# A change to a kernel

A Trainium2 kernel in raw Bass. Each change is traced through the code before it is run; then its result is given, and at the end why.

## The inputs

The reference program's inputs, by name, type and shape:

~~~text
L0_attn_hidden_states: float32 [2, 2048, 256]
L0_attn_Wq: float32 [256, 256]
L0_attn_bq: float32 [256]
L0_attn_Wqa: float32 [256, 16]
L0_attn_bqa: float32 [16]
L0_attn_Wk: float32 [256, 256]
L0_attn_bk: float32 [256]
L0_attn_Wka: float32 [256, 16]
L0_attn_bka: float32 [16]
L0_attn_Wt: float32 [256, 256]
L0_attn_bt: float32 [256]
L0_ffn_norm_weight: float32 [256]
L0_ffn_router_w: float32 [8, 256]
L0_ffn_sw1: float32 [256, 1024]
L0_ffn_sb1: float32 [1024]
L0_ffn_sw2: float32 [1024, 256]
L0_ffn_sb2: float32 [256]
L0_ffn_ew1: float32 [8, 256, 1024]
L0_ffn_eb1: float32 [8, 1024]
L0_ffn_ew2: float32 [8, 1024, 256]
L0_ffn_eb2: float32 [8, 256]
~~~

## The kernel

This version passes the check below. Parts that the changes do not touch are left out, as marked.

~~~python
from contextlib import ExitStack
import numpy as np
import concourse.bass as bass
from concourse import mybir
ALU = mybir.AluOpType
ACT = mybir.ActivationFunctionType
F32 = mybir.dt.float32
F32R = mybir.dt.float32r
I32 = mybir.dt.int32
U32 = mybir.dt.uint32
X = mybir.AxisListType.X
P = 128
D, KD = 256, 2
H, MH = 1024, 8
E = 8
NH = 16
B, S = 2, 2048
T = B * S
NT = T // P
CH = 4
NC = NT // CH
ROWS = {"S": 4, "A": 4, "B": 2, "C": 1}
PATTERN = "ABACABACABCABACABACABCABABC"
NA, NBT, NCT = (PATTERN.count(k) for k in "ABC")
SLOTS = NA + NBT + NCT
# ... lines 26 to 34 stand in the diff
SCALE = float(D // NH) ** -0.5
C_ID, C_TRI, C_ONE = 0, P, 2 * P
C_EYE = 3 * P
C_HM = C_EYE + KD * D
C_IOTA = C_HM + KD * NH
C_SCAN = C_IOTA + NT * E
# ... lines 41 to 49 stand in the diff
A_WQA = 5 * KD * D
A_WKA = A_WQA + KD * 32
A_BQ = A_WKA + KD * 32
# ... lines 53 to 57 left out
def build(nc, x, consts, attn, norm, bt, wpack, b1pack, b2pack, out):
    with ExitStack() as ctx:
        def sb(name, shape, dt=F32):
            return ctx.enter_context(nc.sbuf_tensor(name, shape, dt))
        def ps(name, shape):
# ... lines 63 to 76 stand in the diff
        pq = sb("pq", [P, B, KD])
        pk = sb("pk", [P, B, KD])
        small = sb("small", [P, B, 8])
        mrow = sb("mrow", [1, B, 32])
        top = sb("top", [P, 8, NT])
# ... lines 82 to 87 left out
        offs = sb("offs", [P, 3, E])
        edge = sb("edge", [P, 2, E])
        lift = sb("lift", [P, 2, E])
        half_u, whole_u, over = sb("half_u", [P, E]), sb("whole_u", [P, E]), sb("over", [P, E])
# ... lines 92 to 105 stand in the diff
        prob = flat[:, 0:B * 512].rearrange("p (b n) -> p b n", b=B)
        route = flat.rearrange("p (r n) -> p r n", r=8)
        pr, pr2, ra, oh1, oh2, oh = (route[:, i, :].rearrange("p (t e) -> p t e", e=E) for i in range(6))
# ... lines 109 to 117 stand in the diff
            stats = early.enter_context(nc.sbuf_tensor("stats", [P, NT, 6], F32))
            ssum, sdif, sm2, mean, var, vare, rstd, nmr = (
                early.enter_context(nc.sbuf_tensor(name, [P, NT], F32))
                for name in ("ssum", "sdif", "sm2", "mean", "var", "vare", "rstd", "nmr"))
            gk = early.enter_context(nc.sbuf_tensor("gk", [P, KD, B, 32], F32))
            pool_sb = early.enter_context(nc.sbuf_tensor("pool_sb", [P, B, KD, NH], F32))
            dtmp = early.enter_context(nc.sbuf_tensor("dtmp", [P, B, KD, NH], F32))
        xhl = sb("xhl", [P, KD, 2, 512], F32R)
# ... lines 126 to 133 stand in the diff
        ident = cst[:, C_ID:C_ID + P]
        tri = cst[:, C_TRI:C_TRI + P]
        ones = cst[:, C_ONE:C_ONE + P]
        iota = cst[:, C_IOTA:C_IOTA + NT * E].rearrange("p (t e) -> p t e", e=E)
# ... lines 138 to 152 left out
        aq = spare[:, 1, 832:896].rearrange("p (k h) -> p k h", k=KD)
        bk_ = spare[:, 1, 896:1024].rearrange("p (b k h) -> p b k h", b=B, k=KD)
        crow, chi = xin[0:2, 0, 0, 0:D], xin[0:2, 0, 1, 0:D]
# ... lines 156 to 165 stand in the diff
        x_loaded = [sem(f"x_loaded{c}") for c in range(NC)]
        cst_loaded, att_loaded, bt_loaded = sem("cst_loaded"), sem("att_loaded"), sem("bt_loaded")
        raw_loaded = [sem("raw_loaded0"), sem("raw_loaded1")]
        b_loaded = [sem("b_loaded0"), sem("b_loaded1")]
        w_hi = [sem("w1_hi"), sem("w2_hi")]
        w_lo = [sem("w1_lo"), sem("w2_lo")]
# ... lines 172 to 182 stand in the diff
        xnT_ps, xnT_ready = sem("xnT_ps"), sem("xnT_ready")
        fold_ps, fold_sb = sem("fold_ps"), sem("fold_sb")
        rowmax_ready, rowmaxT_ps, headmax_ready = sem("rowmax_ready"), sem("rowmaxT_ps"), sem("headmax_ready")
        max_ps = sem("max_ps")
        score_ps, bias_ready, prob_ready = sem("score_ps"), sem("bias_ready"), sem("prob_ready")
        pooled_div, pooledT_ps = sem("pooled_div"), sem("pooledT_ps")
        rsum_ready, probT_ps, probT_ready = sem("rsum_ready"), sem("probT_ps"), sem("probT_ready")
        pooled_ps, pooled_sb = sem("pooled_ps"), sem("pooled_sb")
        headed_ps, headed_sb = sem("headed_ps"), sem("headed_sb")
        mix_ready, m_ps, m_ready, crow_ready = sem("mix_ready"), sem("m_ps"), sem("m_ready"), sem("crow_ready")
        proj_ps, x1_ready = sem("proj_ps"), sem("x1_ready")
        var2_ready, zscale_ready = sem("var2_ready"), sem("zscale_ready")
        z_even, z_odd, zT_ps, zT_ready = sem("z_even"), sem("z_odd"), sem("zT_ps"), sem("zT_ready")
        nmr2_ready = sem("nmr2_ready")
        logits_sb, lgT_ps = sem("logits_sb"), sem("lgT_ps")
        logits_ps, el_ready, onehot_ready = sem("logits_ps"), sem("el_ready"), sem("onehot_ready")
        rank_ps, routed = sem("rank_ps"), sem("routed")
        up_ps, hid_ready, down_done, out_done = sem("up_ps"), sem("hid_ready"), sem("down_done"), sem("out_done")
        blkT_ps = sem("blkT_ps")
        combined_half = sem("combined_half")
        token_rows = [sem(f"token_rows{r}") for r in range(RING)]
        combined, out_stored = sem("combined"), sem("out_stored")
        kinds = "S" * SA + PATTERN + "S" * SZ
        NG = len(kinds)
        nrow = [ROWS[k] for k in kinds]
        G0 = [sum(2 * r for r in nrow[:g]) for g in range(NG + 1)]
        Q0 = [sum(nrow[:g]) for g in range(NG + 1)]
        use = [min(max(g - SA + 1, 0), SLOTS + 1) for g in range(NG)]
        nth = [kinds[:g].count(kinds[g]) for g in range(NG)]
        slot_of = [nth[g] + {"A": 0, "B": NA, "C": NA + NBT}[kinds[g]] for g in range(SA, SA + SLOTS)]
        unit_of = [{"A": 4 * nth[g], "B": 4 * NA + 2 * nth[g], "C": 4 * NA + 2 * NBT + nth[g]}[kinds[g]]
# ... lines 214 to 219 stand in the diff
            def load_x(c):
                sp.dma_start(x_sb[:, c * CH:(c + 1) * CH, :],
                             x_rows[:, c * CH:(c + 1) * CH, :]).then_inc(x_loaded[c], 16)
            load_x(0)
            load_x(1)
            sp.dma_start(cst[:, :], consts).then_inc(cst_loaded, 16)
            load_x(2)
            load_x(3)
            sp.dma_start(att[:, :], attn).then_inc(att_loaded, 16)
            sp.dma_start(nw[:, :], norm).then_inc(att_loaded, 16)
            for c in range(4, NC):
                load_x(c)
            sp.dma_start(bt_bc[:, :], bt.to_broadcast([P, D])).then_inc(bt_loaded, 16)
            def matrix(u, h, e):
                if not (isinstance(u, int) and u == 0):
                    sp.wait_ge(w_lo[h], u)
                src = wpack[e] if isinstance(e, int) else wpack[bass.ds(e, 1)].rearrange("a p n -> (a p) n")
                sp.dma_start(raw[:, h, :], src[:, h * W2:(h + 1) * W2]).then_inc(raw_loaded[h], 16)
            def biases(u, e):
                if isinstance(e, int):
                    one, two = b1pack[e], b2pack[e:e + 1, :]
                else:
# ... lines 242 to 257 stand in the diff
                if t >= 4 * SA:
                    sp.wait_ge(out_done, Q0[SA + SLOTS] + t - 4 * SA + 2)
                sp.dma_start(out_rows[:, t:t + 2, :], x_sb[:, t:t + 2, :]).then_inc(out_stored, 16)
            def expert_id(j):
                return sp.value_load(eid[0:1, slot_of[j]:slot_of[j] + 1], min_val=0, max_val=E - 1)
            sp.wait_ge(routed, 1)
            e = expert_id(0)
# ... lines 265 to 281 stand in the diff
                matrix(u + 1, 0, e)
                matrix(u + 1, 1, e)
                sp.wait_ge(out_done, Q0[g])
# ... lines 285 to 295 stand in the diff
                store_rows(n)
# ... lines 297 to 308 stand in the diff
                nc.gpsimd.tensor_tensor(rstd[:, a:z], vare[:, a:z], half[:], ALU.pow).then_inc(rstd_ready, 1)
            for c in range(NC):
# ... lines 311 to 348 stand in the diff
            def turn_rows(q):
                pe.wait_ge(xn_even, q + 1)
                pe.wait_ge(xn_odd, q + 1)
# ... lines 352 to 393 left out
            def turn_max(i):
                pe.wait_ge(rowmax_ready, i + 1)
                nc.tensor.transpose(psD[0:1, i % B, 0:P], small[:, i % B, 1:2], ident).then_inc(rowmaxT_ps, 1)
# ... lines 397 to 442 left out
            def project(q):
# ... lines 444 to 450 left out
                for tt in range(2):
                    t = 2 * q + tt
                    dst = psU[:, proj_bank[q], tt * D:(tt + 1) * D]
# ... lines 454 to 539 left out
            router(1)
            def ranks():
                pe.wait_ge(onehot_ready, 1)
# ... lines 543 to 558 stand in the diff
                for j in range(2 * nrow[g]):
                    n = G0[g] + j
# ... lines 561 to 572 stand in the diff
                for q in range(nrow[g]):
                    n = Q0[g] + q
                    if n >= 2:
# ... lines 576 to 592 stand in the diff
                    last = nc.tensor.transpose(psU[:, r, i * P:(i + 1) * P], lgT[:, r, i * P:(i + 1) * P], ident)
                last.then_inc(lgT_ps, 1)
            pe.wait_ge(el_ready, 2)
            for g in range(NG):
# ... lines 597 to 606 stand in the diff
        def _(act):
            copy = ACT.Copy
            def rows_out(q):
                act.wait_ge(xnT_ps, q + 1)
                nc.scalar.activation(xT[:, :, q * 256:(q + 1) * 256],
                                     psT[:, q % 2, :].rearrange("p (k n) -> p k n", k=KD),
                                     copy).then_inc(xnT_ready, 1)
            for c in range(NC):
                act.wait_ge(nmr_ready, c + 1)
                for t in range(c * CH + 1, (c + 1) * CH, 2):
                    nc.scalar.activation(z_sb[:, t, :], x_sb[:, t, :], ACT.Identity, bias=nmr[:, t:t + 1],
                                         scale=rstd[:, t:t + 1]).then_inc(xn_odd, 1)
# ... lines 619 to 621 left out
            def split_hi(h, u, slot):
                act.wait_ge(raw_loaded[h], 16 * (u + 1))
                for half in (slice(0, W2 // 2), slice(W2 // 2, W2)):
                    nc.scalar.activation(whi[:, slot, half], raw[:, h, half], copy).then_inc(w_hi[h], 1)
# ... lines 626 to 630 left out
            def probs_out(i):
                act.wait_ge(probT_ps, i + 1)
                nc.scalar.activation(eT[:, i % B].rearrange("p i g h -> p (i g h)"), psU[:, 2 + i % B, :],
                                     copy).then_inc(probT_ready, 1)
            def pooled_out(i):
                b = i % B
                act.wait_ge(rsum_ready, i + 1)
                nc.scalar.activation(pooled[:, b, :], psD[:, b, C_POOL:C_POOL + D], copy,
                                     scale=small[:, b, 6:7]).then_inc(pooled_div, 1)
            def mix_out(b):
                act.wait_ge(m_ps, b + 1)
                nc.scalar.activation(mt[:, b].rearrange("p k n -> p (k n)"), psU[:, b, :], copy).then_inc(m_ready, 1)
            def z_out(q):
                act.wait_ge(zT_ps, q + 1)
                for k in range(KD):
                    last = nc.scalar.activation(xT[:, k, q * 256:(q + 1) * 256], psT[:, q % 2, k * 256:(k + 1) * 256],
                                                copy, scale=nw[:, k:k + 1])
                last.then_inc(zT_ready, 1)
            def logits_out(r):
                act.wait_ge(logits_ps, r + 1)
                nc.scalar.activation(lgT[:, r, :], psD[:, r, :], copy).then_inc(logits_sb, 1)
# ... lines 652 to 668 left out
            for c in range(NC):
# ... lines 670 to 672 left out
                for t in range(c * CH + 1, (c + 1) * CH, 2):
                    nc.scalar.activation(z_sb[:, t, :], x_sb[:, t, :], ACT.Identity, bias=nmr[:, t:t + 1],
                                         scale=zscale[:, t:t + 1]).then_inc(z_odd, 1)
                z_out(2 * c)
                z_out(2 * c + 1)
                if c == NC // 2:
# ... lines 679 to 692 stand in the diff
                    if n >= 4:
# ... lines 694 to 704 stand in the diff
            for r in range(2):
                act.wait_ge(lgT_ps, r + 1)
                nc.scalar.activation(
                    pr[:, r * 16:(r + 1) * 16, :].rearrange("p (g i) e -> p i g e", g=4),
                    psU[:, r, :].rearrange("p (i g e) -> p i g e", i=4, g=4)[:, :, :, 0:E],
# ... lines 710 to 717 stand in the diff
                    nc.scalar.activation(tot[:], psD[:, 1, NT * E:2 * NT * E].rearrange("p (t e) -> p e t", e=E),
                                         copy).then_inc(rank_read, 1)
                if g + 1 < NG and use[g + 1] > use[g]:
                    u = use[g + 1]
                    act.wait_ge(down_done, Q0[g])
# ... lines 723 to 725 left out
        def _(dve):
            count = [0]
            def link(ins):
                count[0] += 1
                ins.then_inc(dve_step, 1)
                dve.wait_ge(dve_step, count[0])
            V = nc.vector
            def moments(c, rms, ready):
# ... lines 734 to 746 left out
                V.scalar_tensor_tensor(vare[:, a:z], vare[:, a:z], EPS_RMS, var[:, a:z],
                                       ALU.mult, ALU.add).then_inc(ready, 1)
            def normalise(c):
                dve.wait_ge(rstd_ready, c + 1)
                a, z = c * CH, (c + 1) * CH
                V.scalar_tensor_tensor(nmr[:, a:z], mean[:, a:z], -1.0, rstd[:, a:z],
                                       ALU.mult, ALU.mult).then_inc(nmr_ready, 1)
                for t in range(a, z, 2):
                    V.tensor_scalar(z_sb[:, t, :], x_sb[:, t, :], mean[:, t:t + 1], rstd[:, t:t + 1],
                                    ALU.subtract, ALU.mult).then_inc(xn_even, 1)
            def row_max(i):
                dve.wait_ge(score_ps, i + 1)
                V.tensor_reduce(small[:, i % B, 1:2], psU[:, i % B, :], X, ALU.max).then_inc(rowmax_ready, 1)
# ... lines 760 to 842 left out
            def project_chunk(c):
                for q in (2 * c, 2 * c + 1):
                    dve.wait_ge(proj_ps, q + 1)
                    pair = x_sb[:, 2 * q:2 * q + 2, :]
# ... lines 847 to 853 left out
            def normalise_chunk(c):
                dve.wait_ge(zscale_ready, c + 1)
                a, z = c * CH, (c + 1) * CH
                V.scalar_tensor_tensor(nmr[:, a:z], mean[:, a:z], -1.0, zscale[:, a:z],
                                       ALU.mult, ALU.mult).then_inc(nmr2_ready, 1)
                for t in range(a, z, 2):
                    V.tensor_scalar(z_sb[:, t, :], x_sb[:, t, :], mean[:, t:t + 1], zscale[:, t:t + 1],
                                    ALU.subtract, ALU.mult).then_inc(z_even, 1)
# ... lines 862 to 896 left out
            for c in range(4, NC + 1):
                if c < NC:
                    project_chunk(c)
                normalise_chunk(c - 1)
# ... lines 901 to 909 stand in the diff
                    n = G0[g] + j
                    part = slice(j * 512, (j + 1) * 512)
                    dve.wait_ge(hid_ready, n + 1)
                    if nrow[g] < 4:
                        V.tensor_copy(hhi[:, part], hid[:, n % 4, :]).then_inc(hhi_ready, 1)
                        dve.wait_ge(hhi_ready, casts[g] + j + 1)
                    V.tensor_tensor(hlo[:, part], hid[:, n % 4, :], hhi[:, part].bitcast(F32),
                                    ALU.subtract).then_inc(hlo_ready, 1)
# ... lines 918 to 933 stand in the diff
                    V.tensor_tensor(row, acc[:, 0, :], b2[:, u % 2, :], ALU.add).then_inc(half_added, 1)
                dve.wait_ge(half_added, n + 1)
                V.tensor_tensor(row, acc[:, 1, :], row, ALU.add).then_inc(out_done, 1)
            def half_lo(h, u, n):
                half = slice(n * W2 // 2, (n + 1) * W2 // 2)
                slot = (2 * u + h) % 3
# ... lines 940 to 943 left out
            def finish(g):
                u = use[g] + 1
                fresh = g + 1 < NG and use[g + 1] == u
                if g + 1 < NG:
                    turned_lo(g + 1)
                if nrow[g] == 4:
                    out_rows_of(g, 0)
                    if fresh:
                        half_lo(0, u, 0)
                    out_rows_of(g, 1)
                    if fresh:
                        half_lo(0, u, 1)
                    out_rows_of(g, 2)
                    if fresh:
                        half_lo(1, u, 0)
                        half_lo(1, u, 1)
                    out_rows_of(g, 3)
                else:
                    half_lo(0, u, 0)
                    half_lo(0, u, 1)
                    for q in range(nrow[g]):
                        out_rows_of(g, q)
                    half_lo(1, u, 0)
                    half_lo(1, u, 1)
# ... lines 968 to 1043 left out
            def experts_of_slots():
                rho = cst[:, C_RHO:C_RHO + SLOTS * E].rearrange("p (n e) -> p n e", e=E)
                first = 0
                for row, skip in ((0, 0), (1, NA), (2, NA + NBT)):
                    n = SLOTS - skip
                    last = V.tensor_tensor(bcmp[:, first:first + n, :], rho[:, skip:, :],
                                           ends[:, row:row + 1, :].to_broadcast([P, n, E]), ALU.is_ge)
                    first += n
                link(last)
                nB, nC = NBT + NCT, NCT
                four, two, one = slots[:, 0:SLOTS], slots[:, SLOTS:SLOTS + nB], slots[:, SLOTS + nB:SLOTS + nB + nC]
                more, most = slots[:, SLOTS + nB + nC:SLOTS + 2 * nB + nC], slots[:, SLOTS + 2 * nB + nC:SLOTS + 2 * nB + 2 * nC]
                link(V.tensor_reduce(slots[:, 0:first], bcmp, X, ALU.add))
                V.tensor_scalar(more, two, -float(E), None, ALU.add)
                link(V.tensor_scalar(most, one, -float(E), None, ALU.add))
                V.scalar_tensor_tensor(more, four[:, NA:], float(E), more, ALU.is_ge, ALU.mult)
                link(V.scalar_tensor_tensor(most, two[:, NBT:], float(E), most, ALU.is_ge, ALU.mult))
                link(V.tensor_tensor(four[:, NA:], four[:, NA:], more, ALU.add))
# ... lines 1062 to 1076 stand in the diff
                r = n % RING
                dve.wait_ge(token_rows[r], 32 * (n // RING + 1))
                for k in range(2):
                    for i in range(2):
# ... lines 1081 to 1115 stand in the diff
    c[:, C_ID:C_ID + P] = np.eye(P)
    c[:, C_TRI:C_TRI + P] = p[:, None] < p[None, :]
    c[:, C_ONE:C_ONE + P] = 1
# ... lines 1119 to 1121 left out
    c[:, C_IOTA:C_IOTA + NT * E] = np.tile(np.arange(E), NT)
    c[:, C_SCAN:C_SCAN + E * NT] = np.tile(np.arange(NT) > 0, E)
    c[:, C_THR:C_THR + E * MAXU] = np.tile(np.arange(MAXU) * P, E)
# ... lines 1125 to 1133 stand in the diff
    return np.ascontiguousarray(m.reshape(KD, P, -1).transpose(1, 0, 2).reshape(P, -1))
def kernel(**inputs):
    import concourse.bacc as bacc
    from concourse.bass_utils import run_bass_kernel_spmd
    a = {k: np.asarray(v) for k, v in inputs.items()}
    A, F = "L0_attn_", "L0_ffn_"
# ... lines 1140 to 1170 left out
~~~

## The check

Each version is built for the chip and then run in the instruction-level simulator with its race detector on. The run must end, and the outputs must be finite and agree with the reference within bounds. A version can fail by a data race, a semaphore race, a deadlock, NaN or inf, wrong values, a read of memory that it has not written, or a refusal by the build. The simulator fills memory that was never written with NaN and refuses most reads of bytes that still belong to an earlier tile. The race detector takes semaphore waits and drains, with what follows from them, as order. Queue order serves between TensorE's matmuls and transposes, except in the row-tile case below; on another engine it does not order a compute instruction's write after an earlier compute instruction's read, whatever the distance. It also counts as data races, when nothing orders them, two engines on one PSUM bank and 32-partition quadrant, reads included; two matmuls from different row tiles of one tiling mode into one bank and quadrant; and two Pool instructions in which different Q7 cores both read or both write the same 16 partitions, the cores being counted from each operand's start partition. A wait on an engine's compute instruction covers its earlier compute instructions. Most reads of SBUF or PSUM bytes last written under another tensor's name are refused, padding included.

## Change 1, to the kernel above

~~~diff
--- before.py
+++ after.py
@@ -26,9 +26,12 @@
 UNITS = 4 * NA + 2 * NBT + NCT
 ROW_B, ROW_C, ROW_END = 4 * NA * P, (4 * NA + 2 * NBT) * P, UNITS * P
 SH = NT // 4
-SA = 6
+SA = 5
 SZ = SH - SA
-DZ = D + 1
+FIND = 2
+CW = 72
+NP = 2 * NT
+PAIRS = 8
 MAXU = T // P
 W2 = KD * H
 EPS_LN, EPS_RMS, EPS_W = 1e-5, 1e-8, 1e-6
@@ -41,9 +44,10 @@
 C_THR = C_SCAN + E * NT
 C_RHO = C_THR + E * MAXU
 C_CUM = C_RHO + SLOTS * E
-C_DEST = C_CUM + 3 * E
-C_SPARE = C_DEST + 2 * NT
-C_HILO = C_SPARE + 1
+C_LANE = C_CUM + 3 * E
+C_TILE = C_LANE + P
+C_ROW = C_TILE + NP
+C_HILO = C_ROW + 1
 C_ALL = C_HILO + 1
 A_WQ, A_WK, A_WT = 0, KD * D, 2 * KD * D
 A_WQT, A_WKT = 3 * KD * D, 4 * KD * D
@@ -63,14 +67,12 @@
             return ctx.enter_context(nc.psum_tensor(name, shape, F32))
         def sem(name):
             return ctx.enter_context(nc.semaphore(name))
-        xs = nc.dram_tensor("expert_in", [ROW_END, DZ], F32).ap()
+        zs = nc.dram_tensor("token_in", [T, D], F32).ap()
         ys = nc.dram_tensor("token_out", [2 * T, D], F32).ap()
         x_sb = sb("x_sb", [P, NT, D])
-        z_rows = sb("z_sb", [P, NT, DZ])
-        z_sb = z_rows[:, :, 0:D]
+        xT = sb("xT", [P, KD, T])
         cst = sb("cst", [P, C_ALL])
         nw = sb("nw", [P, KD])
-        zero = sb("zero", [P, DZ])
         half = sb("half", [P, CH])
         zscale = sb("zscale", [P, NT])
         dred = sb("dred", [P, B, KD])
@@ -92,14 +94,17 @@
         base = sb("base", [P, 4])
         slots = sb("slots", [P, SLOTS + 2 * NBT + 4 * NCT])
         eid = sb("eid", [P, SLOTS], I32)
-        idx = sb("idx", [P, UNITS], U32)
         pos = sb("pos", [P, 2, NT], U32)
+        dst = sb("dst", [P, CW], U32)
+        src = sb("src", [P, CW], U32)
         raw = sb("raw", [P, 2, W2])
         w = sb("w", [P, 3, 2, W2], F32R)
         whi, wlo = w[:, :, 0, :], w[:, :, 1, :]
         b1 = sb("b1", [P, 2, MH])
         b2 = sb("b2", [P, 2, D])
-        xin = sb("xin", [P, 2, 4, DZ])
+        with ExitStack() as routing:
+            lane_hot = routing.enter_context(nc.sbuf_tensor("lane_hot", [P, 2, PAIRS, P], F32R))
+        xin = sb("xin", [P, 2, 4, D])
         fold = sb("fold", [P, 2, B, KD, D])
         gt, mt = fold[:, 0], fold[:, 1]
         flat = fold[:].rearrange("p a b k d -> p (a b k d)")
@@ -109,9 +114,13 @@
         tot, inc = (route[:, i, :].rearrange("p (e t) -> p e t", e=E) for i in (6, 7))
         thr = route[:, 2, :].rearrange("p (e m) -> p e m", e=E)
         bcmp = flat[:, 0:(SLOTS + NBT + 2 * NCT) * E].rearrange("p (n e) -> p n e", e=E)
+        late = flat[:, 4 * NT * E:]
+        place = late[:, 0:2 * NP].rearrange("p (s n) -> p s n", s=2)
+        part = late[:, 2 * NP:4 * NP].bitcast(U32).rearrange("p (s n) -> p s n", s=2)
+        found = late[:, 4 * NP:4 * NP + 3 * CW].rearrange("p (s c) -> p s c", s=3)
         yo = flat[:, 0:4 * D].rearrange("p (r d) -> p r d", r=4)
         with ExitStack() as early:
-            xT = early.enter_context(nc.sbuf_tensor("xT", [P, KD, T], F32))
+            z_sb = early.enter_context(nc.sbuf_tensor("z_sb", [P, NT, D], F32))
             att = early.enter_context(nc.sbuf_tensor("att", [P, A_ALL], F32))
             cpair = early.enter_context(nc.sbuf_tensor("cpair", [2, B, D], F32R))
             one2 = early.enter_context(nc.sbuf_tensor("one2", [2, P], F32R))
@@ -126,8 +135,13 @@
         hid = sb("hid", [P, 4, 512])
         hhi = sb("hhi", [P, MH * 512], F32R)
         hlo = sb("hlo", [P, MH * 512], F32R)
-        RING = 6
-        ring = z_rows[:, 0:4 * RING, 0:D].rearrange("p (r k t) d -> p r k t d", k=2, t=2)
+        RING = 4
+        ring = [xT[:, r // 2, (r % 2) * 4 * D:(r % 2 + 1) * 4 * D].rearrange("p (k t d) -> p k t d", k=2, t=2)
+                for r in range(RING)]
+        spot = w[:, 2].rearrange("p s n -> p (s n)")
+        HOT = PAIRS * CW
+        value_hot = [spot[:, 2 * i * HOT:2 * (i + 1) * HOT].rearrange("p (n s c) -> p n s c", s=2, c=CW) for i in range(2)]
+        unit_hot = [spot[:, (4 + i) * HOT:(5 + i) * HOT].rearrange("p (n c) -> p n c", c=CW) for i in range(2)]
         psT = ps("psT", [P, 2, 512])
         psU = ps("psU", [P, 4, 512])
         psD = ps("psD", [P, 2, 512])
@@ -156,10 +170,10 @@
         lgT = flat[:, 0:1024].rearrange("p (r n) -> p r n", r=2)
         x_rows = x.rearrange("b (t p) d -> p (b t) d", p=P)
         out_rows = out.rearrange("b (t p) d -> p (b t) d", p=P)
-        xs_rows = xs.rearrange("(n p) d -> p n d", p=P)
+        zs_rows = zs.rearrange("(n p) d -> p n d", p=P)
         ys_rows = ys.rearrange("(k n p) d -> k p n d", k=2, p=P)
-        dest = cst[:, C_DEST:C_DEST + 2 * NT].bitcast(I32).rearrange("p (k t o) -> p k t o", k=2, o=1)
-        z_dest = z_rows[:, :, D:DZ].bitcast(I32)
+        lanes = cst[:, C_LANE:C_LANE + P].rearrange("p (o j) -> p o j", o=1)
+        tiles = cst[:, C_TILE:C_TILE + NP].rearrange("p (n o) -> p n o", o=1)
         C_POOL, C_HEAD = 0, D
         C_FOLD = C_HEAD + KD * NH
         C_MAX, C_SUM, C_SB = C_FOLD + KD * 32, C_FOLD + KD * 32 + 1, C_FOLD + KD * 32 + 2
@@ -172,11 +186,12 @@
         xhi_ready, xlo_ready = sem("xhi_ready"), sem("xlo_ready")
         hhi_ready, hlo_ready, rank_read = sem("hhi_ready"), sem("hlo_ready"), sem("rank_read")
         xin_loaded = [sem("xin_loaded0"), sem("xin_loaded1")]
+        z_stored = [sem(f"z_stored{i}") for i in range(3)]
+        unit_hot_ready, lane_hot_ready, value_hot_ready = sem("unit_hot_ready"), sem("lane_hot_ready"), sem("value_hot_ready")
+        found_ps = sem("found_ps")
         y_stored = [sem(f"y_stored{r}") for r in range(4)]
-        idx_ready, dest_ready = sem("idx_ready"), sem("dest_ready")
+        idx_ready = sem("idx_ready")
         half_added, bias_added = sem("half_added"), sem("bias_added")
-        z_scattered = [[sem(f"z_scattered{k}{h}") for h in range(2)] for k in range(2)]
-        zero_made, zero_filled = sem("zero_made"), sem("zero_filled")
         dve_step, pool_step = sem("dve_step"), sem("pool_step")
         var_ready, rstd_ready = sem("var_ready"), sem("rstd_ready")
         nmr_ready, xn_even, xn_odd = sem("nmr_ready"), sem("xn_even"), sem("xn_odd")
@@ -214,6 +229,7 @@
                    for g in range(SA, SA + SLOTS)]
         casts = [sum(2 * nrow[f] for f in range(g) if kinds[f] in "BC") for g in range(NG)]
         QX = Q0[SA + SLOTS] - Q0[SA]
+        rows_of_side = [sum(nrow[SA + i] for i in range(j + 1) if i % 2 == j % 2) for j in range(SLOTS)]
         block = ctx.enter_context(nc.Block())
         @block.sync
         def _(sp):
@@ -242,16 +258,14 @@
                     one, two = b1pack[bass.ds(e, 1)].rearrange("a p n -> (a p) n"), b2pack[bass.ds(e, 1), :]
                 sp.dma_start(b1[:, u % 2, :], one).then_inc(b_loaded[u % 2], 16)
                 sp.dma_start(b2[:, u % 2, :], two.to_broadcast([P, D])).then_inc(b_loaded[u % 2], 16)
-            def expert_rows(j):
-                n = nrow[SA + j]
-                xs_rows = xs[unit_of[j] * P:(unit_of[j] + n) * P, :].rearrange("(n p) d -> p n d", p=P)
-                sp.dma_start(xin[:, j % 2, 0:n, :], xs_rows).then_inc(xin_loaded[j % 2], 16)
             matrix(0, 0, E)
             matrix(0, 1, E)
             biases(0, E)
-            sp.wait_ge(zero_made, 1)
-            xs_zero = xs.rearrange("(n p) d -> p n d", p=P)
-            sp.dma_start(xs_zero, zero[:].rearrange("p (o d) -> p o d", o=1).to_broadcast([P, UNITS, DZ])).then_inc(zero_filled, 16)
+            for c in range(NC):
+                sp.wait_ge(z_even, 2 * (c + 1))
+                sp.wait_ge(z_odd, 2 * (c + 1))
+                sp.dma_start(zs_rows[:, c * CH:(c + 1) * CH, :],
+                             z_sb[:, c * CH:(c + 1) * CH, :]).then_inc(z_stored[0 if c < 2 else 1 if c < 4 else 2], 16)
             def store_rows(n):
                 t = 2 * n
                 sp.wait_ge(combined, 2 * n + 2)
@@ -265,17 +279,9 @@
             matrix(1, 0, e)
             matrix(1, 1, e)
             biases(1, e)
-            for k in range(2):
-                for h in range(2):
-                    sp.wait_ge(z_scattered[k][h], 16 * NT // 2)
-            expert_rows(0)
             for j in range(SLOTS):
                 g, u = SA + j, j + 1
                 if j + 1 < SLOTS:
-                    if j >= 1:
-                        sp.wait_ge(blkT_ps, g)
-                        sp.wait_ge(idx_ready, j)
-                    expert_rows(j + 1)
                     e = expert_id(j + 1)
                 else:
                     e = E
@@ -285,11 +291,12 @@
                 biases(u + 1, e)
             for r in range(4):
                 sp.wait_ge(y_stored[r], 16 * len(range(r, QX, 4)))
+            sp.wait_ge(xlo_ready, SA)
             for n in range(NT // 2):
                 if n >= RING:
                     sp.wait_ge(combined, 2 * (n - RING) + 2)
                 for k in range(2):
-                    sp.dma_start(ring[:, n % RING, k, :, :], ys_rows[k][:, 2 * n:2 * n + 2, :]).then_inc(token_rows[n % RING], 16)
+                    sp.dma_start(ring[n % RING][:, k, :, :], ys_rows[k][:, 2 * n:2 * n + 2, :]).then_inc(token_rows[n % RING], 16)
                 if n >= RING:
                     store_rows(n - RING)
             for n in range(NT // 2 - RING, NT // 2):
@@ -297,12 +304,8 @@
             sp.wait_ge(out_stored, 16 * NT // 2)
         @block.gpsimd
         def _(pool):
-            nc.gpsimd.memset(zero[:, 0:D], 0.0).then_inc(pool_step, 1)
             nc.gpsimd.memset(half[:], -0.5).then_inc(pool_step, 1)
-            pool.wait_ge(cst_loaded, 16)
-            pool.wait_ge(pool_step, 2)
-            nc.gpsimd.tensor_copy(zero[:, D:DZ].bitcast(I32), cst[:, C_SPARE:C_SPARE + 1].bitcast(I32)).then_inc(zero_made, 1)
-            nc.gpsimd.tensor_copy(z_dest, dest[:, 0]).then_inc(dest_ready, 1)
+            pool.wait_ge(pool_step, 1)
             for c in range(NC):
                 a, z = c * CH, (c + 1) * CH
                 pool.wait_ge(var_ready, c + 1)
@@ -311,38 +314,40 @@
                 a, z = c * CH, (c + 1) * CH
                 pool.wait_ge(var2_ready, c + 1)
                 nc.gpsimd.tensor_tensor(zscale[:, a:z], vare[:, a:z], half[:], ALU.pow).then_inc(zscale_ready, 1)
-            pool.wait_ge(zero_filled, 16)
-            pool.wait_ge(routed, 1)
-            pool.wait_ge(dest_ready, 1)
-            for k in range(2):
-                for t in range(NT):
-                    h, first = divmod(t, NT // 2)
-                    if k == 1 and first == 0:
-                        part = slice(t, t + NT // 2)
-                        pool.wait_ge(z_scattered[0][h], 16 * NT // 2)
-                        nc.gpsimd.tensor_copy(z_dest[:, part], dest[:, 1, part]).then_inc(dest_ready, 1)
-                        pool.wait_ge(dest_ready, 2 + h)
-                    nc.gpsimd.indirect_dma_start(
-                        xs, bass.IndirectOffsetOnAxis(pos[:, k, t:t + 1], 0), z_rows[:, t, :], None
-                    ).then_inc(z_scattered[k][h], 16)
-            def destinations(j):
-                n, y = nrow[SA + j], Q0[SA + j] - Q0[SA]
-                pool.wait_ge(xin_loaded[j % 2], 16 * (j // 2 + 1))
-                nc.gpsimd.tensor_copy(idx[:, y:y + n].rearrange("p (n o) -> p n o", o=1),
-                                      xin[:, j % 2, 0:n, D:DZ].bitcast(U32)).then_inc(idx_ready, 1)
-            destinations(0)
+            pool.wait_ge(b_loaded[0], 32)
+            for c in range(NC):
+                pool.wait_ge(z_even, 2 * (c + 1))
+                pool.wait_ge(z_odd, 2 * (c + 1))
+                rows = x_sb[:, c * CH:(c + 1) * CH, :]
+                nc.gpsimd.tensor_tensor(rows, rows, b2[:, 0:1, :].to_broadcast([P, CH, D]), ALU.add).then_inc(bias_added, 1)
+            def gather(j, q):
+                y = unit_of[j] + q
+                if j >= 2:
+                    pool.wait_ge(blkT_ps, j - 1)
+                nc.gpsimd.indirect_dma_start(
+                    xin[:, j % 2, q, :], None, zs, bass.IndirectOffsetOnAxis(src[:, y:y + 1], 0)
+                ).then_inc(xin_loaded[j % 2], 16)
+            def scatter(j, q):
+                n = Q0[SA + j] - Q0[SA] + q
+                y = unit_of[j] + q
+                pool.wait_ge(out_done, Q0[SA + j] + q + 1)
+                nc.gpsimd.indirect_dma_start(
+                    ys, bass.IndirectOffsetOnAxis(dst[:, y:y + 1], 0), yo[:, n % 4, :], None,
+                    bounds_check=2 * T - 1, oob_is_err=False
+                ).then_inc(y_stored[n % 4], 16)
+            for i in range(3):
+                pool.wait_ge(z_stored[i], (32, 32, 64)[i])
+            pool.wait_ge(idx_ready, 2)
+            for j in range(2):
+                for q in range(nrow[SA + j]):
+                    gather(j, q)
             for j in range(SLOTS):
-                g = SA + j
-                if j + 1 < SLOTS:
-                    destinations(j + 1)
-                pool.wait_ge(idx_ready, j + 1)
-                for q in range(nrow[g]):
-                    y = Q0[g] - Q0[SA] + q
-                    pool.wait_ge(out_done, Q0[g] + q + 1)
-                    nc.gpsimd.indirect_dma_start(
-                        ys, bass.IndirectOffsetOnAxis(idx[:, y:y + 1], 0), yo[:, y % 4, :], None,
-                        bounds_check=2 * T - 1, oob_is_err=False
-                    ).then_inc(y_stored[y % 4], 16)
+                n_in = nrow[SA + j + 2] if j + 2 < SLOTS else 0
+                for q in range(max(n_in, nrow[SA + j])):
+                    if q < n_in:
+                        gather(j + 2, q)
+                    if q < nrow[SA + j]:
+                        scatter(j, q)
         @block.tensor
         def _(pe):
             mm = nc.tensor.matmul
@@ -543,16 +548,22 @@
                 ohf = oh[:].rearrange("p t e -> p (t e)")
                 mm(psD[:, 1, 0:NT * E], tri, ohf, start=True, stop=True)
                 mm(psD[:, 1, NT * E:2 * NT * E], ones, ohf, start=True, stop=True).then_inc(rank_ps, 1)
-            def turn(g):
-                if kinds[g] != "S":
-                    j = g - SA
-                    pe.wait_ge(xin_loaded[j % 2], 16 * (j // 2 + 1))
-                for q in range(nrow[g]):
+            def turn(j):
+                pe.wait_ge(xin_loaded[j % 2], 16 * rows_of_side[j])
+                if j == 0:
+                    pe.wait_ge(idx_ready, 1)
+                for q in range(nrow[SA + j]):
                     for k in range(KD):
-                        src = z_sb[:, 4 * nth[g] + q, k * P:(k + 1) * P] if kinds[g] == "S" else \
-                            xin[:, (g - SA) % 2, q, k * P:(k + 1) * P]
-                        last = nc.tensor.transpose(psT[:, k, q * P:(q + 1) * P], src, ident)
+                        last = nc.tensor.transpose(psT[:, k, q * P:(q + 1) * P], xin[:, j % 2, q, k * P:(k + 1) * P], ident)
                 last.then_inc(blkT_ps, 1)
+            def find(i):
+                pe.wait_ge(lane_hot_ready, i + 1)
+                pe.wait_ge(value_hot_ready, i + 1)
+                for n in range(PAIRS):
+                    last = mm(psT[:, 0, 0:2 * CW], lane_hot[:, i % 2, n, :],
+                              value_hot[i % 2][:, n].rearrange("p s c -> p (s c)"),
+                              start=(i == 0 and n == 0), stop=(i == NP // PAIRS - 1 and n == PAIRS - 1))
+                last.then_inc(found_ps, 1)
             def up(g, slot):
                 pe.wait_ge(xlo_ready, g + 1)
                 rows, per = nrow[g] * P, 4 // nrow[g]
@@ -561,12 +572,12 @@
                     if n >= 4:
                         pe.wait_ge(hid_ready, n - 3)
                     for i in range(per):
-                        dst = psU[:, n % 4, i * rows:(i + 1) * rows]
+                        acc = psU[:, n % 4, i * rows:(i + 1) * rows]
                         for k in range(KD):
                             col = slice(k * H + (j * per + i) * P, k * H + (j * per + i + 1) * P)
-                            mm(dst, whi[:, slot, col], xhl[:, k, 0, 0:rows], start=(k == 0), stop=False)
-                            mm(dst, whi[:, slot, col], xhl[:, k, 1, 0:rows], start=False, stop=False)
-                            last = mm(dst, wlo[:, slot, col], xhl[:, k, 0, 0:rows], start=False, stop=(k == KD - 1))
+                            mm(acc, whi[:, slot, col], xhl[:, k, 0, 0:rows], start=(k == 0), stop=False)
+                            mm(acc, whi[:, slot, col], xhl[:, k, 1, 0:rows], start=False, stop=False)
+                            last = mm(acc, wlo[:, slot, col], xhl[:, k, 0, 0:rows], start=False, stop=(k == KD - 1))
                     last.then_inc(up_ps, 1)
             def down(g, slot):
                 rows = nrow[g] * P
@@ -576,17 +587,17 @@
                         pe.wait_ge(out_done, n - 1)
                     if n == 1:
                         pe.wait_ge(rank_read, 1)
-                    dst = psD[:, n % 2, :].rearrange("p (s n) -> p s n", s=2)
+                    acc = psD[:, n % 2, :].rearrange("p (s n) -> p s n", s=2)
                     for c in range(MH):
                         if q == 0 and c * rows % 512 == 0:
                             pe.wait_ge(hlo_ready, G0[g] + c * rows // 512 + 1)
                         part = slice(c * rows + q * P, c * rows + (q + 1) * P)
                         col = slice(c * D, (c + 1) * D)
-                        mm(dst, hhi[:, part], w[:, slot, :, col], start=(c == 0), stop=False)
-                        last = mm(dst[:, 1, :], hlo[:, part], whi[:, slot, col], start=False, stop=(c == MH - 1))
+                        mm(acc, hhi[:, part], w[:, slot, :, col], start=(c == 0), stop=False)
+                        last = mm(acc[:, 1, :], hlo[:, part], whi[:, slot, col], start=False, stop=(c == MH - 1))
                     last.then_inc(down_done, 1)
-            pe.wait_ge(zT_ready, NT // 2)
-            turn(0)
+                    if g == FIND:
+                        find(2 + q)
             for r in range(2):
                 pe.wait_ge(logits_sb, r + 1)
                 for i in range(4):
@@ -597,10 +608,16 @@
                 u = use[g]
                 pe.wait_ge(w_lo[0], u + 1)
                 up(g, 2 * u % 3)
-                if g + 1 < NG:
-                    turn(g + 1)
+                if 0 <= g + 1 - SA < SLOTS:
+                    turn(g + 1 - SA)
                 if g == 0:
                     ranks()
+                if g == FIND:
+                    find(0)
+                    find(1)
+                if g == FIND + 1:
+                    find(6)
+                    find(7)
                 pe.wait_ge(w_lo[1], u + 1)
                 down(g, (2 * u + 1) % 3)
         @block.scalar
@@ -679,14 +696,30 @@
                     logits_out(0)
             logits_out(1)
             def turned_hi(g):
-                act.wait_ge(blkT_ps, g + 1)
                 rows = nrow[g] * P
-                for k in range(KD):
-                    last = nc.scalar.activation(xhl[:, k, 0, 0:rows], psT[:, k, 0:rows], copy, scale=nw[:, k:k + 1])
+                if kinds[g] == "S":
+                    if g:
+                        act.wait_ge(up_ps, G0[g])
+                    else:
+                        act.wait_ge(z_stored[0], 32)
+                    t = nth[g] * rows
+                    for k in range(KD):
+                        last = nc.scalar.activation(xhl[:, k, 0, :], xT[:, k, t:t + rows], copy)
+                else:
+                    act.wait_ge(blkT_ps, g - SA + 1)
+                    for k in range(KD):
+                        last = nc.scalar.activation(xhl[:, k, 0, 0:rows], psT[:, k, 0:rows], copy, scale=nw[:, k:k + 1])
                 last.then_inc(xhi_ready, 1)
+            def row_values(i):
+                act.wait_ge(unit_hot_ready, i + 1)
+                nc.scalar.activation(value_hot[i % 2][:, :, 0, :], unit_hot[i % 2].bitcast(F32), copy,
+                                     scale=cst[:, C_ROW:C_ROW + 1]).then_inc(value_hot_ready, 1)
             def hidden(g):
                 u, rows, per = use[g], nrow[g] * P, 4 // nrow[g]
                 act.wait_ge(b_loaded[u % 2], 32 * (u // 2 + 1))
+                if g == 0:
+                    act.wait_ge(z_stored[1], 32)
+                    act.wait_ge(z_stored[2], 64)
                 for j in range(2 * nrow[g]):
                     n = G0[g] + j
                     act.wait_ge(up_ps, n + 1)
@@ -694,11 +727,11 @@
                         act.wait_ge(hlo_ready, n - 3)
                     for i in range(per):
                         m = j * per + i
-                        src = psU[:, n % 4, i * rows:(i + 1) * rows]
-                        last = nc.scalar.activation(hid[:, n % 4, i * rows:(i + 1) * rows], src, ACT.Relu,
+                        acc = psU[:, n % 4, i * rows:(i + 1) * rows]
+                        last = nc.scalar.activation(hid[:, n % 4, i * rows:(i + 1) * rows], acc, ACT.Relu,
                                                     bias=b1[:, u % 2, m:m + 1])
                         if rows == 512:
-                            last = nc.scalar.activation(hhi[:, j * 512:(j + 1) * 512], src, ACT.Relu,
+                            last = nc.scalar.activation(hhi[:, j * 512:(j + 1) * 512], acc, ACT.Relu,
                                                         bias=b1[:, u % 2, m:m + 1])
                     last.then_inc(hid_ready, 1)
             turned_hi(0)
@@ -710,8 +743,21 @@
                     ACT.Exp, scale=-1.0).then_inc(el_ready, 1)
             for g in range(NG):
                 hidden(g)
+                if g == FIND:
+                    row_values(2)
                 if g + 1 < NG:
                     turned_hi(g + 1)
+                if g == FIND:
+                    row_values(3)
+                    row_values(4)
+                    row_values(5)
+                if g == FIND - 1:
+                    row_values(0)
+                    row_values(1)
+                if g == FIND + 1:
+                    row_values(6)
+                    row_values(7)
+                    act.wait_ge(found_ps, NP // PAIRS)
                 if g == 0:
                     act.wait_ge(rank_ps, 1)
                     nc.scalar.activation(posm[:], psD[:, 1, 0:NT * E].rearrange("p (t e) -> p e t", e=E), copy)
@@ -901,9 +947,13 @@
             def turned_lo(g):
                 dve.wait_ge(xhi_ready, g + 1)
                 rows = nrow[g] * P
+                t = nth[g] * rows
                 for k in range(KD):
-                    last = V.scalar_tensor_tensor(xhl[:, k, 1, 0:rows], psT[:, k, 0:rows], nw[:, k:k + 1],
-                                                  xhl[:, k, 0, 0:rows].bitcast(F32), ALU.mult, ALU.subtract)
+                    if kinds[g] == "S":
+                        last = V.tensor_tensor(xhl[:, k, 1, :], xT[:, k, t:t + rows], xhl[:, k, 0, :].bitcast(F32), ALU.subtract)
+                    else:
+                        last = V.scalar_tensor_tensor(xhl[:, k, 1, 0:rows], psT[:, k, 0:rows], nw[:, k:k + 1],
+                                                      xhl[:, k, 0, 0:rows].bitcast(F32), ALU.mult, ALU.subtract)
                 last.then_inc(xlo_ready, 1)
             def hidden(g):
                 for j in range(2 * nrow[g]):
@@ -918,16 +968,15 @@
             def out_rows_of(g, q):
                 n, u = Q0[g] + q, use[g]
                 acc = psD[:, n % 2, :].rearrange("p (s n) -> p s n", s=2)
-                dve.wait_ge(b_loaded[u % 2], 32 * (u // 2 + 1))
                 if kinds[g] == "S":
                     row = x_sb[:, 4 * nth[g] + q, :]
-                    V.tensor_tensor(row, row, b2[:, u % 2, :], ALU.add).then_inc(bias_added, 1)
+                    dve.wait_ge(bias_added, nth[g] + 1)
                     dve.wait_ge(down_done, n + 1)
-                    dve.wait_ge(bias_added, 4 * nth[g] + q + 1)
                     V.tensor_tensor(row, acc[:, 0, :], row, ALU.add).then_inc(half_added, 1)
                 else:
                     y = n - Q0[SA]
                     row = yo[:, y % 4, :]
+                    dve.wait_ge(b_loaded[u % 2], 32 * (u // 2 + 1))
                     dve.wait_ge(down_done, n + 1)
                     if y >= 4:
                         dve.wait_ge(y_stored[y % 4], 16 * (y // 4))
@@ -1062,15 +1111,63 @@
                 link(V.tensor_tensor(four[:, NA + NBT:], four[:, NA + NBT:], most, ALU.add))
                 link(V.tensor_scalar(four, four, float(E - 1), None, ALU.min))
                 V.tensor_copy(eid[:], four).then_inc(routed, 1)
+            def lane_and_unit():
+                whole = pos[:].rearrange("p k t -> p (k t)")
+                units, rest = part[:, 0, :], part[:, 1, :]
+                V.tensor_scalar(units, whole, 7, None, ALU.logical_shift_right)
+                link(V.tensor_scalar(rest, whole, P - 1, None, ALU.bitwise_and))
+                V.tensor_copy(place[:, 0, :], units)
+                link(V.tensor_copy(place[:, 1, :], rest))
+            def hot(i):
+                pair = slice(i * PAIRS, (i + 1) * PAIRS)
+                unit, lane = (place[:, s, pair].rearrange("p (n o) -> p n o", o=1) for s in range(2))
+                if i >= 2:
+                    dve.wait_ge(found_ps, i - 1)
+                V.tensor_tensor(unit_hot[i % 2], lanes[:, :, 0:CW].to_broadcast([P, PAIRS, CW]),
+                                unit.to_broadcast([P, PAIRS, CW]), ALU.is_equal).then_inc(unit_hot_ready, 1)
+                V.tensor_tensor(lane_hot[:, i % 2], lanes.to_broadcast([P, PAIRS, P]),
+                                lane.to_broadcast([P, PAIRS, P]), ALU.is_equal)
+                dve.wait_ge(unit_hot_ready, i + 1)
+                V.tensor_tensor(value_hot[i % 2][:, :, 1, :], unit_hot[i % 2].bitcast(F32),
+                                tiles[:, pair].to_broadcast([P, PAIRS, CW]), ALU.mult).then_inc(lane_hot_ready, 1)
+            def rows_of_slots():
+                dve.wait_ge(found_ps, NP // PAIRS)
+                row, tile = psT[:, 0, 0:CW], psT[:, 0, CW:2 * CW]
+                V.tensor_copy(found[:, 0, :], row)
+                link(V.tensor_scalar(found[:, 1, :], row, 0.0, float(2 * T + 1), ALU.is_equal, ALU.mult))
+                link(V.scalar_tensor_tensor(found[:, 2, :], tile, float(P), found[:, 0, :], ALU.mult, ALU.add))
+                V.scalar_tensor_tensor(dst[:], found[:, 2, :], -1.0, found[:, 1, :], ALU.add, ALU.add).then_inc(idx_ready, 1)
+                dve.wait_ge(idx_ready, 1)
+                V.tensor_scalar(src[:], dst[:], T - 1, None, ALU.bitwise_and).then_inc(idx_ready, 1)
             counts()
             out_rows_of(0, 0)
             places()
             out_rows_of(0, 1)
+            experts_of_slots()
+            out_rows_of(0, 2)
             positions()
-            out_rows_of(0, 2)
-            experts_of_slots()
             out_rows_of(0, 3)
-            for g in range(1, SA + SLOTS):
+            hidden(1)
+            lane_and_unit()
+            turned_lo(2)
+            hot(0)
+            out_rows_of(1, 0)
+            out_rows_of(1, 1)
+            hot(1)
+            out_rows_of(1, 2)
+            out_rows_of(1, 3)
+            hidden(2)
+            for q in range(4):
+                hot(2 + q)
+                out_rows_of(2, q)
+                if q == 0:
+                    turned_lo(3)
+            hidden(3)
+            hot(6)
+            hot(7)
+            finish(3)
+            rows_of_slots()
+            for g in range(4, SA + SLOTS):
                 hidden(g)
                 finish(g)
             def combine(n):
@@ -1081,35 +1178,18 @@
                         t = 2 * n + i
                         if k:
                             dve.wait_ge(combined_half, t + 1)
-                        V.scalar_tensor_tensor(x_sb[:, t, :], ring[:, r, k, i, :], top[:, 6 + k, t:t + 1], x_sb[:, t, :],
+                        V.scalar_tensor_tensor(x_sb[:, t, :], ring[r][:, k, i, :], top[:, 6 + k, t:t + 1], x_sb[:, t, :],
                                                ALU.mult, ALU.add).then_inc(combined if k else combined_half, 1)
-            g = SA + SLOTS
-            hidden(g)
-            turned_lo(g + 1)
-            out_rows_of(g, 0)
-            combine(0)
-            out_rows_of(g, 1)
-            combine(1)
-            out_rows_of(g, 2)
-            combine(2)
-            out_rows_of(g, 3)
-            combine(3)
-            g += 1
-            hidden(g)
-            for n in range(4, 8):
-                combine(n)
-            out_rows_of(g, 0)
-            for n in range(8, 10):
-                combine(n)
-            out_rows_of(g, 1)
-            for n in range(10, 12):
-                combine(n)
-            out_rows_of(g, 2)
-            for n in range(12, 14):
-                combine(n)
-            out_rows_of(g, 3)
-            for n in range(14, 16):
-                combine(n)
+            done = 0
+            for g in range(SA + SLOTS, NG):
+                hidden(g)
+                if g + 1 < NG:
+                    turned_lo(g + 1)
+                for q in range(4):
+                    out_rows_of(g, q)
+                    while done < NT // 2 and done < 2 * (4 * (g - SA - SLOTS) + q + 1):
+                        combine(done)
+                        done += 1
 def constants():
     c = np.zeros((P, C_ALL), np.float32)
     p = np.arange(P)
@@ -1125,9 +1205,9 @@
     first = np.concatenate([np.arange(NA) * 4 * P, ROW_B + np.arange(NBT) * 2 * P, ROW_C + np.arange(NCT) * P])
     c[:, C_RHO:C_RHO + SLOTS * E] = np.repeat(first, E)
     c[:, C_CUM:C_CUM + 3 * E] = np.tile(np.arange(E) > 0, 3)
-    token = np.arange(2 * NT)[None, :] * P + p[:, None]
-    c[:, C_DEST:C_DEST + 2 * NT] = token.astype(np.int32).view(np.float32)
-    c[:, C_SPARE] = (2 * T + p).astype(np.int32).view(np.float32)
+    c[:, C_LANE:C_LANE + P] = np.arange(P)
+    c[:, C_TILE:C_TILE + NP] = np.arange(NP)
+    c[:, C_ROW] = p + 1
     c[1, C_HILO] = -1
     return c
 def rows_first(m):
~~~

### Trace

1. Hunks in order.
- Constants: SA 6→5, so SZ=3. FIND=2, CW=72, NP=64 and PAIRS=8 are new; DZ goes.
- `cst`: C_LANE, C_TILE and C_ROW replace C_DEST and C_SPARE.
- DRAM and SBUF: `zs` replaces `xs`; `xT` becomes permanent and `z_sb` moves into `early`; `dst`, `src`, `lane_hot` (under `xin`), `late` views, `spot` in `w[:, 2]`, and a 4-slot ring in `xT` are new.
- Semaphores: `z_stored`, `unit_hot_ready`, `lane_hot_ready`, `value_hot_ready` and `found_ps` are new; the scatter and zero ones go.
- SP: stores z to `zs`, drops `expert_rows`, adds `xlo_ready` before ring loads.
- Pool: bias add on `x_sb`, gathers, scatters.
- PE: `turn(j)` for slots only, `find`.
- ACT: `turned_hi` from `xT`, `row_values`.
- DVE: `lane_and_unit`, `hot`, `rows_of_slots`, new order, new combine loop.

2. Sizes. PATTERN has A=12, B=8, C=7, so SLOTS=27 and UNITS=48+16+7=71, under CW=72. `spot` has 4096 elements; value_hot takes 4·576=2304 and unit_hot ends at 3456. `late` starts at 1024 of 2048; place, part and found take 128+128+216=472. `yo` ends at 1024. `lane_hot` and `xin` are both 8 KiB.

3. Do writes over `z_sb` wait for its stores? On the allocation as printed, xhl covers tiles 0–7, hid tiles 8–15 and hhi tiles 16–31. `turned_hi(0)` waits `z_stored[0], 32`, which is chunks 0 and 1. `hidden(0)` waits `z_stored[1], 32` and `z_stored[2], 64`, chunks 2–3 and 4–7. The totals are full counts, which is what the Trainium skill requires for DMAs sharing a semaphore. DVE's xhl low half follows `xhi_ready`. Ordered.

4. Does `find` cycle? DVE hot(0) follows turned_lo(2); ACT row_values(0) follows turned_hi(2), so it is reachable. Hot(1) needs down row 5, which PE finishes before up(2). On PE at g=2: find(0), find(1), down rows with find(2)..find(5); at g=3, find(6), find(7). Hot(2) needs found_ps 1, given after up(2). Hot(3) needs found_ps 2. out_rows_of(2,1) needs find(2), already fed by row_values(2). The last, hot(7), needs found_ps 6, given in down(2). No cycle.

5. Buffer reuse in `hot`: `dve.wait_ge(found_ps, i - 1)` means find(i-2) is complete, and that waited for both value halves, so unit_hot, value_hot and lane_hot are free. ACT's `found_ps` wait at g=3 precedes the weight split at g=4 into slot 2. DVE's `rows_of_slots` wait does the same for its half.

6. Values: row is p+1 and tile is n, so dst = 128n+p; an empty place gives -1+8193=8192, past 2T-1 and dropped by `bounds_check`. src = dst & 4095 gives the token, or 0 for empties. `xT` already carries `nw`, so S groups copy without scale. Consistent.

7. Slots: gather(j) waits `blkT_ps, j - 1`, so side j%2 is free. turn(0) waits `idx_ready, 1`, after the psT reads are linked. turn(j) waits the cumulative `rows_of_side`. Scatter(j-1) never waits for a later group than PE needs: gather(j+1) wants only turn(j-1). No cycle. The body of `positions` is left out; the half_added waits after it cover its `pos` write before `lane_and_unit`.

8. Pool's bias add waits z_even and z_odd per chunk and `b_loaded[0], 32`; DVE waits `bias_added, nth[g] + 1`. The trailing S groups use the shared matrix E, so one bias serves. Ordered.

9. The ring occupies `xT` columns 0–2047 of both k, S groups 0–3. Trailing S groups are nth 5, 6, 7, columns from 2560. `xlo_ready, SA` covers the earlier readers. Safe.

10. The combine loop. SA+SLOTS=32, NG=35. Trailing groups: g=32 (nth 5, tiles 20–23), g=33 (nth 6, tiles 24–27), g=34 (nth 7, tiles 28–31). The limit is `2 * (4 * (g - SA - SLOTS) + q + 1)`. At g=32 it goes 2, 4, 6, 8: tiles 0–15. At g=33 it goes 10, 12, 14, 16. Does a combine ever come before the S output of its own tile? At g=33, q=2 the limit 14 runs combine(12) and combine(13), the latter on tiles 26 and 27. Tile 27 is `4 * nth[g] + q` = 24+3, the row of out_rows_of(33, 3), issued next.

11. Follow the order at that point. combine(13) ends with `dve.wait_ge(combined_half, 28)` and then a `V.scalar_tensor_tensor(x_sb[:, 27, :], ...)` incrementing `combined` to 28. out_rows_of(33, 3) then does `dve.wait_ge(bias_added, 7)`, `dve.wait_ge(down_done, n + 1)` and `V.tensor_tensor(row, acc[:, 0, :], row, ALU.add)`, reading and writing tile 27. No wait names `combined`. Could `down_done` carry the order? PE's down for that row waits `out_done, n - 1`, which is met by row q=1 of this group, and hlo_ready of hidden(33); both precede combine(13). `bias_added` is Pool's early work. So DVE's write and its following read of tile 27 are unordered. The Trainium skill's VectorE page says the DRAIN does not make a same-engine read-after-write safe, citing a tail read stale without a semaphore.

12. Other tiles: tile 26 gets out_rows_of(33,2) and then combine(13), and the combined_half wait of combine(12) between them covers it. Tiles 28–31 are combined at g=33, q=3, before g=34; tiles 28 and 29 are covered by combine(15)'s waits, and tiles 30 and 31 by later half_added waits. Only tile 27 has no cover.

13. Weighing. The routing, overlays and gathers close; no build refusal or cycle was found. The tile 27 pair is unordered on every schedule, since no wait stands between. Sums commute, but a stale read would lose a term. The forecast is a data race on `x_sb[:, 27, :]` between combine(13) and out_rows_of(33, 3).

Verdict before the run: it fails with a data race (chance of passing: 8 in 100).

### Result

The version failed with a data race.

~~~text
RaceCondition: Single-core race (core 0)
WRITE(b2) without proper synchronization with prior op READ(b2) which is Pool instruction #30, but this WRITE is only synchronized with Pool instructions through #27. The current op is SDMA packets on HWDGE queue of SP (qSPDynamicHW) engines 0,1,2,3,4,5,6,7,8,9,10,11,12,13,14,15 (#31 on engine 0).
Prior Instruction I-1111 :  PL TensorTensor wait:S[z_odd]>=16 out=[dt.float32@x_sb_set+7168:[[8192, 128], [1, 1024]]] in=[dt.float32@x_sb_set+7168:[[8192, 128], [1, 1024]], dt.float32@b2_set:[[512, 128], [0, 4], [1, 256]]] op=AluOpType.add  update:S[bias_added]++1
Current Instruction I-155 :  SP DMACopy out=[dt.float32@b2_set:[[512, 128], [1, 256]], R64[SP_bcreg0_lo:SP_bcreg0_hi]] in=[dt.float32@in_b2pack_set:R[SP_tmp_153][[0, 128], [1, 256]], R64[SP_bcreg0_lo:SP_bcreg0_hi]] queue=qSPDynamicHW mode=Copy oob_is_err=True cce_op=AluOpType.bypass single_packet=False ant_dge_precooked=True  update:S[b_loaded0]+=16
~~~

## Trying a fix

Pool instruction #30 (I-1111) adds b2 slot 0 into `x_sb` from offset 7168, tile 28, so chunk 7. SP's I-155 overwrites slot 0, raising `b_loaded0`: this is `biases(2, e)` at j=0. Its cover is `sp.wait_ge(out_done, Q0[g])`, here 20. Those rows belong to S groups 0–4, whose DVE waits reach `bias_added` 5, chunk 4, Pool #27. Chunks 5–7 remain open. Moving the add to Pool, with slot 0 read for all chunks, set this off; step 8 did not check the reload. SP must wait for all NC adds before the slot loop, where one wait covers every reload. The same kind of slip, a missing wait, stands in steps 10–11: combine(13) writes tile 27 before out_rows_of(33, 3); a wait on `combined` mends that.

~~~diff
--- before.py
+++ after.py
@@ -280,4 +280,5 @@
             matrix(1, 1, e)
             biases(1, e)
+            sp.wait_ge(bias_added, NC)
             for j in range(SLOTS):
                 g, u = SA + j, j + 1
@@ -1187,4 +1188,6 @@
                     turned_lo(g + 1)
                 for q in range(4):
+                    if done:
+                        dve.wait_ge(combined, 2 * done)
                     out_rows_of(g, q)
                     while done < NT // 2 and done < 2 * (4 * (g - SA - SLOTS) + q + 1):
~~~

With `bias_added` at 8, every Pool read of slot 0 precedes the reload. The adds need only the z counts and the first `b_loaded0` loads, so no cycle arises. DVE's later bias waits carry that order to tiles 28–31, combined before their own S rows. On DVE, `combined` equals 2·done at each new wait, so tile 27 is ordered and cannot block. The remaining risk is a fault in the slot phase or tail that the first stop hid. Chance of passing: 82 in 100.

The patched version passed the check.

The run confirms the check passes with both hunks together; the patched version was not run on a chip. The reload wait cures the `b2` race and keeps the add on Pool, but also holds back `matrix(2, ...)`; beside `biases(u + 1, e)` would do. The `combined` wait, not proven alone, also holds rows other than tile 27's.

## Why change 1 failed

A reload must come after every read of the old contents. In the passing kernel DVE's `out_rows_of` read `b2` itself, just before the output that raises `out_done`, so the same wait covered every earlier reader. The Trainium skill says engines are ordered only through semaphores, so a chip has the hazard too: a late add would take an expert's bias instead of the shared one.

The trace in hindsight. The outcome was reached by a wrong cause: step 13 rests on tile 27, and the message names `b2`. Step 8 is false. It ends "Ordered." after checking the load and DVE's wait, but not the reload.

Steps 10 and 11 recount the order correctly: combine(13) writes tile 27 just before out_rows_of(33, 3), with no wait between. No run met that second fault by itself; in the patched version `dve.wait_ge(combined, 2 * done)` waits there for 28. Step 13 is false in forecasting "a data race on `x_sb[:, 27, :]`" as the one reported.

Step 12's "Only tile 27 has no cover." is too strong. It weighs DVE against itself and leaves out Pool: combine(14) and combine(15) rewrite tiles 28–31 at g=33, when DVE has waited for `bias_added` 7 at most, and Pool's add on those tiles is the eighth. The patched version's wait on SP covers that too, since DVE later waits for loads that SP issues after it. Step 7 could not see the body of `positions`; the patched version passed the check with it unchanged.

To carry over. When a read of a reloaded buffer moves to another engine or runs ahead for later groups, recount what the reload's old wait covers: every read of the old contents must be ordered before the reload, not just those of the groups finished so far.
